# Filler matmuls on the tensor engine between the end of attention and the first token gathers

A Trainium2 kernel in raw Bass, reviewed for correctness before it was run.

## The reference

~~~python
import numpy as np
import jax
import jax.numpy as jnp
def _softmax(x, axis=-1):
    return jax.nn.softmax(x, axis=axis)
def _gelu(x):
    return jax.nn.gelu(x, approximate=True)
def _silu(x):
    return jax.nn.silu(x)
def _sigmoid(x):
    return jax.nn.sigmoid(x)
def _layernorm(x, axis=-1, eps=1e-05):
    m = jnp.mean(x, axis=axis, keepdims=True)
    v = jnp.var(x, axis=axis, keepdims=True)
    return (x - m) / jnp.sqrt(v + eps)
def _scatter_add(tgt, idx, src, axis=0):
    return tgt.at[idx].add(src)
def _segment_sum(src, seg, n):
    return jax.ops.segment_sum(src, seg, n)
kernel_name = 'mk_vit_tower_cls_d1_tok_img1024_r4_31ead9'
def setup_inputs(seed: int=0):
    np.random.seed(seed)
    _w = jnp.asarray
    def _rec_inputs():
        import jax
        import jax.numpy as jnp
        _rk = jax.random.key(seed)
        x = -0.00016672 + 0.999947 * jax.random.normal(jax.random.fold_in(_rk, 1), (16, 3, 96, 96), jnp.float32)
        cls_tok = 0.02 * jax.random.normal(jax.random.fold_in(_rk, 5), (1, 1, 256), jnp.float32)
        return (x, cls_tok)
    x, cls_tok = _rec_inputs()
    def _L0_tok_setup():
        import jax, jax.numpy as jnp
        import numpy as np
        B, C, H, W = (64, 3, 96, 96)
        P = 16
        HP, WP = (H // P, W // P)
        N = HP * WP
        F = C * P * P
        D = 256
        key = jax.random.key(seed)
        k1, k2, k3, k4, k5 = jax.random.split(key, 5)
        data = jax.random.normal(k1, (B, C, H, W), dtype=jnp.float32)
        lim = 1.0 / np.sqrt(F)
        W_lin = jax.random.uniform(k2, (D, F), minval=-lim, maxval=lim, dtype=jnp.float32)
        b_lin = jax.random.uniform(k3, (D,), minval=-lim, maxval=lim, dtype=jnp.float32)
        class_token = jax.random.normal(k4, (1, 1, D), dtype=jnp.float32)
        position_embeddings = jax.random.normal(k5, (1, N + 1, D), dtype=jnp.float32)
        return {'data': data, 'W_lin': W_lin, 'b_lin': b_lin, 'class_token': class_token, 'position_embeddings': position_embeddings}
    _L0_tok_all = _L0_tok_setup()
    _L0_tok_in = {k: v for k, v in _L0_tok_all.items() if k in ('W_lin', 'b_lin', 'class_token', 'position_embeddings')}
    del _L0_tok_all
    def _L0_attn_setup():
        import jax, jax.numpy as jnp
        import numpy as np
        B, T, EMB, HEADS = (4, 512, 256, 16)
        CHUNK = EMB // HEADS
        key = jax.random.key(seed)
        kx, kq, kk, kv, ku = jax.random.split(key, 5)
        s = CHUNK ** (-0.5)
        return {'x': jax.random.normal(kx, (B, T, EMB), jnp.float32), 'Wq': jax.random.normal(kq, (CHUNK, CHUNK), jnp.float32) * s, 'Wk': jax.random.normal(kk, (CHUNK, CHUNK), jnp.float32) * s, 'Wv': jax.random.normal(kv, (CHUNK, CHUNK), jnp.float32) * s, 'Wu': jax.random.normal(ku, (EMB, EMB), jnp.float32) * EMB ** (-0.5), 'bu': jnp.zeros((EMB,), jnp.float32)}
    _L0_attn_all = _L0_attn_setup()
    _L0_attn_in = {k: v for k, v in _L0_attn_all.items() if k in ('Wq', 'Wk', 'Wv', 'Wu', 'bu')}
    del _L0_attn_all
    def _L0_ffn_setup():
        import jax, jax.numpy as jnp
        import numpy as np
        DIM = 256
        NUM_EXPERTS = 8
        HIDDEN = 1024
        CAP_FACTOR = 2.0
        B, S = (4, 512)
        key = jax.random.key(seed)
        ks = jax.random.split(key, 6)
        scale_r = 1.0 / np.sqrt(DIM)
        scale_1 = 1.0 / np.sqrt(DIM)
        scale_2 = 1.0 / np.sqrt(HIDDEN)
        return {'x': jax.random.normal(ks[0], (B, S, DIM), dtype=jnp.float32), 'router_w': jax.random.uniform(ks[1], (NUM_EXPERTS, DIM), jnp.float32, -scale_r, scale_r), 'w1': jax.random.uniform(ks[2], (NUM_EXPERTS, DIM, HIDDEN), jnp.float32, -scale_1, scale_1), 'b1': jax.random.uniform(ks[3], (NUM_EXPERTS, HIDDEN), jnp.float32, -scale_1, scale_1), 'w2': jax.random.uniform(ks[4], (NUM_EXPERTS, HIDDEN, DIM), jnp.float32, -scale_2, scale_2), 'b2': jax.random.uniform(ks[5], (NUM_EXPERTS, DIM), jnp.float32, -scale_2, scale_2)}
    _L0_ffn_all = _L0_ffn_setup()
    _L0_ffn_in = {k: v for k, v in _L0_ffn_all.items() if k in ('router_w', 'w1', 'b1', 'w2', 'b2')}
    del _L0_ffn_all
    return {'x': x, 'cls_tok': cls_tok, 'L0_tok_W_lin': _L0_tok_in['W_lin'], 'L0_tok_b_lin': _L0_tok_in['b_lin'], 'L0_tok_class_token': _L0_tok_in['class_token'], 'L0_tok_position_embeddings': _L0_tok_in['position_embeddings'], 'L0_attn_Wq': _L0_attn_in['Wq'], 'L0_attn_Wk': _L0_attn_in['Wk'], 'L0_attn_Wv': _L0_attn_in['Wv'], 'L0_attn_Wu': _L0_attn_in['Wu'], 'L0_attn_bu': _L0_attn_in['bu'], 'L0_ffn_router_w': _L0_ffn_in['router_w'], 'L0_ffn_w1': _L0_ffn_in['w1'], 'L0_ffn_b1': _L0_ffn_in['b1'], 'L0_ffn_w2': _L0_ffn_in['w2'], 'L0_ffn_b2': _L0_ffn_in['b2']}
def reference(x, cls_tok, L0_tok_W_lin, L0_tok_b_lin, L0_tok_class_token, L0_tok_position_embeddings, L0_attn_Wq, L0_attn_Wk, L0_attn_Wv, L0_attn_Wu, L0_attn_bu, L0_ffn_router_w, L0_ffn_w1, L0_ffn_b1, L0_ffn_w2, L0_ffn_b2):
    import jax
    import jax.numpy as jnp
    def _L0_tok_ref(data, W_lin, b_lin, class_token, position_embeddings):
        import jax, jax.numpy as jnp
        import numpy as np
        B, C, H, W = (64, 3, 96, 96)
        P = 16
        HP, WP = (H // P, W // P)
        N = HP * WP
        F = C * P * P
        D = 256
        b = data.shape[0]
        x = data.reshape(b, C, HP, P, WP, P)
        x = x.transpose(0, 2, 4, 1, 3, 5).reshape(b, N, F)
        x = jnp.einsum('bnf,df->bnd', x, W_lin) + b_lin
        cls = jnp.broadcast_to(class_token, (b, 1, D))
        out = jnp.concatenate([cls, x], axis=1) + position_embeddings
        return out
    def _L0_attn_ref(x, Wq, Wk, Wv, Wu, bu):
        import jax, jax.numpy as jnp
        import numpy as np
        B, T, EMB, HEADS = (4, 512, 256, 16)
        CHUNK = EMB // HEADS
        b, t, d = x.shape
        h = HEADS
        c = d // h
        xh = x.reshape(b, t, h, c)
        scale = d ** (-0.25)
        q = jnp.einsum('bthc,oc->btho', xh, Wq) * scale
        k = jnp.einsum('bthc,oc->btho', xh, Wk) * scale
        v = jnp.einsum('bthc,oc->btho', xh, Wv)
        scores = jnp.einsum('bihc,bjhc->bhij', q, k)
        i = jnp.arange(t)[:, None]
        j = jnp.arange(t)[None, :]
        scores = jnp.where(j > i, -jnp.inf, scores)
        attn = jax.nn.softmax(scores, axis=-1)
        y = jnp.einsum('bhij,bjhc->bihc', attn, v).reshape(b, t, d)
        return y @ Wu.T + bu
    def _L0_ffn_ref(x, router_w, w1, b1, w2, b2):
        import jax, jax.numpy as jnp
        import numpy as np
        DIM = 256
        NUM_EXPERTS = 8
        HIDDEN = 1024
        CAP_FACTOR = 2.0
        B, S = (4, 512)
        Bz, Sz, Dz = x.shape
        E = router_w.shape[0]
        capacity = max(1, int(Sz * CAP_FACTOR / E) + 1)
        scores = jax.nn.softmax(jnp.einsum('bsd,ed->bse', x, router_w), axis=-1)
        scores_t = jnp.swapaxes(scores, 1, 2)
        gate_vals, sel_idx = jax.lax.top_k(scores_t, capacity)
        b_idx = jnp.arange(Bz)[:, None, None]
        tokens = x[b_idx, sel_idx]
        h = jnp.einsum('becd,edh->bech', tokens, w1) + b1[None, :, None, :]
        h = jax.nn.gelu(h, approximate=False)
        y = jnp.einsum('bech,ehd->becd', h, w2) + b2[None, :, None, :]
        gated = y * gate_vals[..., None]
        out = jnp.zeros_like(x).at[b_idx, sel_idx].add(gated)
        return out
    h = _L0_tok_ref(x, L0_tok_W_lin, L0_tok_b_lin, L0_tok_class_token, L0_tok_position_embeddings)
    h = jnp.concatenate([jnp.broadcast_to(cls_tok, (h.shape[0], 1, h.shape[2])), h], axis=1)
    h = h + _L0_attn_ref(_layernorm(h, axis=-1), L0_attn_Wq, L0_attn_Wk, L0_attn_Wv, L0_attn_Wu, L0_attn_bu)
    h = h + _L0_ffn_ref(_layernorm(h, axis=-1), L0_ffn_router_w, L0_ffn_w1, L0_ffn_b1, L0_ffn_w2, L0_ffn_b2)
    return h
_drawn_inputs = setup_inputs
def setup_inputs(seed=0):
    import zlib
    import numpy as np
    out = dict(_drawn_inputs(seed))
    spreads = {'L0_attn_bu': (0.0, 0.1)}
    factors = {'L0_ffn_b1': 8.0, 'L0_ffn_b2': 8.0}
    for name, (base, spread) in spreads.items():
        noise = np.random.default_rng([zlib.crc32(name.encode()), seed]).standard_normal(out[name].shape)
        drawn = base * np.exp(spread * noise) if base else spread * noise
        out[name] = jnp.asarray(drawn.astype(out[name].dtype))
    for name, factor in factors.items():
        out[name] = (out[name] * factor).astype(out[name].dtype)
    return out
~~~

## The kernel before

This version passed the check below.

Parts that the change does not touch are left out, as marked.

~~~python
from contextlib import ExitStack
import concourse.bass as bass
from concourse import mybir
B, C_IN, IMG, PATCH = 16, 3, 96, 16
D, HEADS, HC = 256, 16, 16
NPATCH = (IMG // PATCH) ** 2
S = NPATCH + 2
TOK = B * S
F = C_IN * PATCH * PATCH
KF = F // 128
E, HID = 8, 1024
NH = HID // 128
CAP = max(1, int(S * 2.0 / E) + 1)
SLOTS = B * CAP
GB = 3
GT = GB * S
G = -(-B // GB)
GTP = G * GT
PAIRS = B // 2
UNITS = G // 2
QW = 64
POS = 18
TRIPLES = POS // 3
VC = HC + 1
NBUF = 4
MASKED = -1e30
WARM, WARM_UP = 512, 2
SETS = ((0, G // 2), (G // 2, G))
SET_ROWS = [(min(b * GB, B) - a * GB) * E for a, b in SETS]
SLOTS_A = SETS[0][1] * GB * CAP
C_ID, C_KM, C_M3, C_PAT, C_ZM, C_D38, C_LM, C_E8, C_I64 = 0, 128, 132, 148, 178, 181, 219, 231, 239
C_CM = C_I64 + 64
C_END = C_CM + 8 * S
# ... lines 34 to 41 left out
def tower(nc, xp, wl, rows_a, rows_b, bd, wu, bu, rw, w1, b1, w2, b2, consts, out):
    fp32, bf16 = mybir.dt.float32, mybir.dt.bfloat16
    ALU, ACT, AX = mybir.AluOpType, mybir.ActivationFunctionType, mybir.AxisListType
    with ExitStack() as ctx:
        def sb(name, shape, dt=fp32):
            return ctx.enter_context(nc.sbuf_tensor(name, shape, dt))
        def sem(name):
            return ctx.enter_context(nc.semaphore(name))
        const = sb("const", [128, C_END])
        ident = const[:, C_ID:C_ID + 128]
        constb = sb("constb", [128, C_END - C_E8], bf16)
        e8b = constb[:, 0:8]
# ... lines 54 to 116 left out
        bank = [ctx.enter_context(nc.psum_tensor(f"bank{i}", [128, 512], fp32)) for i in range(8)]
        S_BANK, V_BANK, P_BANK, Y_BANK = (0, 1), 2, (3, 4), 5
        WARM_BANK = 0
        PATCH_BANK = (6, 7, 6, 7, 6, 7)
        T_BANK = ((2, 3, 4, 5, 6, 7), (7, 7, 7, 1, 6, 7))
        Q_BANK, K_BANK = (0, 6, 6), (1, 7, 7)
        O_BANK = (6, 6, 6, 6, 6, 7)
        LOGIT_BANK, LOGIT_COL = (7, 5), 256
        ROUTE_BANK = 2
        GATHER_BANK = (0, 1, 3, 6, 2, 5)
        F1_BANK, F2_BANK = (0, 1, 3, 4), (2, 5)
        GATE_BANK = (7, 6, 7)
        YQ_BANK = ((5, 6) * (G // 2), (0, 1, 3, 4, 6, 7))
        SC_BANK = ((2, 7) * (G // 2), (2, 5, 0, 1, 2, 5))
# ... lines 131 to 348 left out
        def _(dve):
# ... lines 350 to 491 left out
            TOPK_STEPS = 10
# ... lines 493 to 503 left out
                dve.wait_ge(topk_done, TOPK_STEPS * k + 2)
                nc.vector.max(top[r, k, 1, :], rv2[r, k, :]).then_inc(topk_done, 1)
            def compare_with_least(k):
                r = slice(0, SET_ROWS[k])
                least = top[r, k, 1, CAP - 9:CAP - 8]
                dve.wait_ge(topk_done, TOPK_STEPS * k + 3)
                nc.vector.tensor_scalar(isgt[r, k, :], bank[ROUTE_BANK][r, 0:S], least, 0.0, ALU.is_gt, ALU.add,
                                        accum_out=ngt[r, k:k + 1]).then_inc(topk_done, 1)
                nc.vector.tensor_scalar(iseq[r, k, :], bank[ROUTE_BANK][r, 0:S], least, None,
                                        ALU.is_equal).then_inc(topk_done, 1)
            def rank_equals(k):
                r = slice(0, SET_ROWS[k])
                dve.wait_ge(topk_done, TOPK_STEPS * k + 5)
                nc.vector.tensor_tensor_scan(ceq[r, k, :], iseq[r, k, :], iseq[r, k, :], ngt[r, k:k + 1], ALU.add,
                                             ALU.bypass).then_inc(topk_done, 1)
            def equals_that_fit(k):
                r = slice(0, SET_ROWS[k])
                dve.wait_ge(topk_done, TOPK_STEPS * k + 6)
                nc.vector.scalar_tensor_tensor(fits[r, k, :], ceq[r, k, :], float(CAP), iseq[r, k, :], ALU.is_le,
                                               ALU.mult).then_inc(topk_done, 1)
            def count_picked(k):
                r = slice(0, SET_ROWS[k])
                dve.wait_ge(topk_done, TOPK_STEPS * k + 7)
                nc.vector.tensor_tensor_scan(cpick[r, k, :], fits[r, k, :], isgt[r, k, :], 0.0, ALU.add,
                                             ALU.add).then_inc(topk_done, 1)
                nc.vector.tensor_tensor(picked[r, k, :], fits[r, k, :], isgt[r, k, :], ALU.add).then_inc(topk_done, 1)
            def slot_numbers(k):
                r = slice(0, SET_ROWS[k])
                dve.wait_ge(topk_done, TOPK_STEPS * k + 9)
                nc.vector.tensor_tensor(slot[r, k, :], cpick[r, k, :], picked[r, k, :], ALU.mult).then_inc(topk_done, 1)
            def spread_slots(k):
                a, b = SETS[k]
                r, n, nb = slice(0, SET_ROWS[k]), SET_ROWS[k], SET_ROWS[k] // E
                dve.wait_ge(topk_done, TOPK_STEPS * k + 10)
                nc.vector.tensor_tensor(lall[r, a * GB:a * GB + nb, :], slot[r, k, :].unsqueeze(1).to_broadcast([n, nb, S]),
                                        const[r, C_LM:C_LM + nb].unsqueeze(2).to_broadcast([n, nb, S]),
                                        ALU.mult).then_inc(lall_done, 1)
            def select(g):
                k = 0 if g < SETS[0][1] else 1
                dve.wait_ge(slot_ps, k + 1)
                n, m, c0 = rows(g), pics(g) * CAP, (g - SETS[k][0]) * E
                nc.vector.tensor_tensor(sel[0:n, g, 0:E * m].rearrange("p (e s) -> p e s", e=E),
                                        bank[ROUTE_BANK][0:n, c0:c0 + E].unsqueeze(2).to_broadcast([n, E, m]),
                                        const[0:n, C_PAT:C_PAT + m].unsqueeze(1).to_broadcast([n, E, m]),
                                        ALU.is_equal).then_inc(sel_done, 1)
            def take_tokens(g):
                dve.wait_ge(gather_ps, g + 1)
                n = pics(g) * CAP
                nc.vector.tensor_copy(tokT[:, :, :, g * GB * CAP:g * GB * CAP + n],
                                      bank[GATHER_BANK[g]][:, 0:2 * E * n].rearrange("p (c e s) -> p c e s", c=2, e=E)
                                      ).then_inc(gather_dve, 1)
            def take_gates(r):
                dve.wait_ge(sgt_ps, r + 1)
                for k in range(4):
                    q, g = k // 2, 2 * r + k % 2
                    n, m = rows(g), 4 * pics(g) * CAP
                    last = nc.vector.tensor_copy(sgT[0:m, q, g, 0:n], bank[GATE_BANK[r]][0:m, k * GT:k * GT + n])
                last.then_inc(sgt_done, 1)
            nc.vector.memset(shared[:, 0:WARM], 0.0).then_inc(warm_ready, 1)
            norm_stats(0, 0)
            norm_stats(1, 0)
            norm_apply(0, 0)
            norm_stats(2, 0)
            norm_apply(1, 0)
            norm_apply(2, 0)
            norm_stats(3, 0)
            norm_apply(3, 0)
            norm_stats(4, 0)
            spread_k(0)
            take_v(0)
            norm_apply(4, 0)
            norm_stats(5, 0)
            subtract_max(0)
            norm_apply(5, 0)
            take_v(1)
            spread_k(1)
            subtract_max(1)
            divide(0)
            take_v(2)
            subtract_max(2)
            divide(1)
            take_v(3)
            spread_k(2)
            for p in range(3, 7):
                subtract_max(p)
                divide(p - 1)
                if p >= 4:
                    norm_apply(p - 4, 1)
                take_v(p + 1)
                if p < 6:
                    norm_stats(p - 3, 1)
            subtract_max(7)
            router_max(0)
            weight_sums(6)
            router_shift(0)
            divide_y(6)
            router_sum(0)
            add_rows(3, 1)
            router_reciprocal(0)
            row_stats(3, 1)
            router_columns(0)
            mean_var(3, 1)
            router_divide(0)
            best_eight(0)
            var_eps(3, 1)
            without_best_eight(0)
            next_eight(0)
            compare_with_least(0)
            weight_sums(7)
            rank_equals(0)
            divide_y(7)
            equals_that_fit(0)
            newton_square(3, 1)
            count_picked(0)
            newton_factor(3, 1)
            slot_numbers(0)
            newton_apply(3, 1)
            spread_slots(0)
            normalise(3, 1)
            add_rows(4, 1)
            select(0)
            row_stats(4, 1)
            select(1)
            mean_var(4, 1)
            select(2)
            var_eps(4, 1)
            add_rows(5, 1)
            row_stats(5, 1)
            newton_square(4, 1)
            mean_var(5, 1)
            newton_factor(4, 1)
            var_eps(5, 1)
            newton_apply(4, 1)
            normalise(4, 1)
            newton_square(5, 1)
            newton_factor(5, 1)
            newton_apply(5, 1)
            normalise(5, 1)
            take_tokens(1)
            router_max(1)
            router_shift(1)
            router_sum(1)
            router_reciprocal(1)
            router_columns(1)
            router_divide(1)
            best_eight(1)
            without_best_eight(1)
            next_eight(1)
            compare_with_least(1)
            rank_equals(1)
            equals_that_fit(1)
            count_picked(1)
            slot_numbers(1)
            spread_slots(1)
            select(3)
            select(4)
            select(5)
            take_gates(0)
            take_tokens(3)
            take_tokens(5)
            take_gates(1)
            take_gates(2)
            def take_ye(e):
                for c in range(2):
                    dve.wait_ge(f2_ps, 2 * e + c + 1)
                    bias = b2s[:, 2 * e + c:2 * e + c + 1]
                    full, m, w = (G - 1) * GB * CAP, GB * CAP, pics(G - 1) * CAP
                    nc.vector.tensor_scalar(
                        yeT[:, c, e // 4, 0:4 * full].rearrange("p (g e s) -> p g e s", g=G - 1, e=4)[:, :, e % 4, :],
                        bank[F2_BANK[c]][:, 0:full].rearrange("p (g s) -> p g s", s=m), bias, None, ALU.add)
                    nc.vector.tensor_scalar(yeT[:, c, e // 4, 4 * full + e % 4 * w:4 * full + (e % 4 + 1) * w],
                                            bank[F2_BANK[c]][:, full:SLOTS], bias, None, ALU.add).then_inc(ye_done, 1)
            def add_out(q, g):
                n = rows(g)
                dve.wait_ge(sc_ps, q * G + g + 1)
                if q == 1:
                    dve.wait_ge(ob_done, g + 1)
                nc.vector.tensor_tensor(ob[0:n, g, :], bank[SC_BANK[q][g]][0:n, 0:D],
                                        (h if q == 0 else ob)[0:n, g, :], ALU.add).then_inc(ob_done, 1)
            dve.wait_ge(in_b, 32)
            for e in range(E):
                if e == 4:
                    for g in range(G + 2):
                        if g < G:
                            dve.wait_ge(yq_ps, g + 1)
                            n = 4 * pics(g) * CAP
                            nc.vector.tensor_copy(yq[0:n, g, :], bank[YQ_BANK[0][g]][0:n, 0:D]).then_inc(yq_dve, 1)
                        if g >= 2:
                            add_out(0, g - 2)
                take_ye(e)
            for g in range(G):
                add_out(1, g)
        @block.tensor
        def _(pe):
            def mm(out_, lhsT, rhs, start=True, stop=True, **kw):
                return nc.tensor.matmul(out_, lhsT, rhs, start=start, stop=stop, **kw)
            def warm_up():
                pe.wait_ge(warm_ready, 1)
                for _ in range(WARM_UP):
                    mm(bank[WARM_BANK][:, 0:WARM], shared[:, 0:128], shared[:, 0:WARM])
            def patches(g):
                n = rows(g)
                pe.wait_ge(in_xp[g], 16)
                if g >= 2:
                    pe.wait_ge(h_done, g - 1)
                x = xps[:, KF * GT * g:KF * GT * g + KF * n].rearrange("p (k t) -> p k t", k=KF)
                for k in range(KF):
                    if g == 0 and k % 2 == 0:
                        pe.wait_ge(in_wl[k // 2], 16)
                    last = mm(bank[PATCH_BANK[g]][0:n, 0:D], x[:, k, :], wls[:, k, :], k == 0, k == KF - 1)
                last.then_inc(patch_done, 1)
            def transpose_rows(g, norm):
                n = rows(g)
                pe.wait_ge(xn_done, norm * G + g + 1)
                if norm == 0:
                    if g == 0:
                        pe.wait_ge(in_const, 16)
                    if g == 4:
                        pe.wait_ge(q_done, 2)
                    if g == 5:
                        pe.wait_ge(k_done, 2)
                elif g == 0:
                    pe.wait_ge(k_done, UNITS)
                elif g < 3:
                    pe.wait_ge(xnt_done, G + g)
                elif g == 3:
                    pe.wait_ge(sub_done, PAIRS)
                else:
                    pe.wait_ge(h_done, G + g + 1)
                for c in range(2):
                    last = mm(bank[T_BANK[norm][g]][:, c * n:c * n + n], xn[0:n, g, c * 128:c * 128 + 128],
                              ident[0:n, 0:n], is_transpose=True)
                last.then_inc(xnt_ps, 1)
            def project(u, which, dst, done):
                n = unit_rows(u)
                t0 = 2 * GT * u
                pe.wait_ge(xnt_done, 2 * u + 2)
                if u == 1:
                    pe.wait_ge(h_done, 5 + which)
                if u == 0:
                    pe.wait_ge(in_bd, 16)
                for c in range(2):
                    last = mm(bank[dst][:, c * n:c * n + n], bds[:, which, :], xnT[:, c, t0:t0 + n])
                last.then_inc(done, 1)
            def project_q(u):
                project(u, 0, Q_BANK[u], q_ps)
            def project_k(u):
                project(u, 1, K_BANK[u], k_ps)
            def values(p):
                pe.wait_ge(xnt_done, min(G, (2 * p + 1) // GB + 1))
                if p >= 1:
                    pe.wait_ge(vb_done, p)
                for b in range(2):
                    dst = bank[V_BANK][0:GT, b * D:b * D + D].rearrange("p (f c r) -> p c f r", f=2, c=2)
                    for c in range(2):
                        last = mm(dst[:, c, :, :], xn3[:, c, 2 * p + b, :], bds[:, 2, :])
                last.then_inc(v_ps, 1)
            def scores(p):
                if p == 0:
                    pe.wait_ge(constb_ready, 1)
                else:
                    pe.wait_ge(sub_done, p)
                u = 2 * p // (2 * GB)
                pe.wait_ge(q_done, u + 1)
                pe.wait_ge(km_done, 4 * (u + 1))
                for f in range(2):
                    for b in range(2):
                        mm(bank[S_BANK[f]][64 * b:64 * b + 64, 0:8 * S], id64b[64 * f:64 * f + S, :],
                           causalb[64 * f:64 * f + S, :], True, False, skip_group_check=True)
                for c in range(2):
                    for f in range(2):
                        for b in range(2):
                            t = (2 * p + b) * S
                            last = mm(bank[S_BANK[f]][64 * b:64 * b + 64, 4 * S * c:4 * S * (c + 1)],
                                      qT[64 * f:64 * f + 64, c, 2 * p + b, :], km[64 * f:64 * f + 64, c, :, t:t + S],
                                      False, c == 1, skip_group_check=True)
                last.then_inc(s_ps, 1)
            def transpose_weights(p):
                pe.wait_ge(exp_done, p + 1)
                if p == 0:
                    pe.wait_ge(empty_heads_ready, 1)
                    pe.wait_ge(xnt_done, 3)
                else:
                    pe.wait_ge(pt_done, 2 * p)
                for t in range(TRIPLES):
                    last = mm(bank[P_BANK[t // 4]][0:GT, 128 * (t % 4):128 * (t % 4) + 128],
                              pr[:, p % 2, 3 * t:3 * t + 3, :], ident, is_transpose=True)
                last.then_inc(pt_ps, 1)
            def weigh_values(p):
                pe.wait_ge(pt_done, 2 * p + 2)
                pe.wait_ge(vb_done, p + 1)
                if p == 0:
                    pe.wait_ge(ones_ready, 1)
                    pe.wait_ge(xnt_done, 4)
                else:
                    pe.wait_ge(yt_done, p)
                for t in range(TRIPLES):
                    m = min(3, HEADS - 3 * t)
                    for b in range(2):
                        last = mm(bank[Y_BANK][64 * b:64 * b + 64, 3 * t * VC:(3 * t + m) * VC],
                                  pT[0:GT, p % 2, t, 64 * b:64 * b + 64], vb[0:GT, p % 2, b, 3 * t:3 * t + m, :])
                last.then_inc(pv_ps, 1)
            def transpose_y(p):
                pe.wait_ge(y_done, p + 1)
                for c in range(2):
                    last = mm(bank[Y_BANK][:, c * 128:c * 128 + 128], ys[:, p % 2, 8 * c:8 * c + 8, :], ident,
                              is_transpose=True)
                last.then_inc(yt_ps, 1)
            def attention_out(g):
                n = rows(g)
                if g == 0:
                    pe.wait_ge(in_wu, 16)
                    pe.wait_ge(q_done, UNITS)
                elif g < 5:
                    pe.wait_ge(h_done, G + g)
                else:
                    pe.wait_ge(lsh_done, 1)
                pe.wait_ge(yt_done, pair_needs(g))
                for c in range(2):
                    last = mm(bank[O_BANK[g]][0:n, 0:D], yT[:, c, g * GT:g * GT + n], wus[:, c, :], c == 0, c == 1)
                last.then_inc(o_ps, 1)
            def route(g):
                k = 0 if g < SETS[0][1] else 1
                pe.wait_ge(xnt_done, G + g + 1)
                if g == 0:
                    pe.wait_ge(in_rw, 16)
                if g == G - 1:
                    pe.wait_ge(xnT_pad_ready, 1)
                c0 = LOGIT_COL + (g - SETS[k][0]) * E
                for c in range(2):
                    last = mm(bank[LOGIT_BANK[k]][0:GT, c0:c0 + E], xnT[:, c, g * GT:g * GT + GT], rws[:, c, :],
                              c == 0, c == 1)
                last.then_inc(logit_ps, 1)
            def spread_router(k):
                a, b = SETS[k]
                pe.wait_ge(z_done, k + 1)
                pe.wait_ge(vb_done, PAIRS)
                if k == 1:
                    pe.wait_ge(sel_done, a)
                for g in range(a, b):
                    last = mm(bank[ROUTE_BANK][0:SET_ROWS[k], 0:S], zr[0:rows(g), g, 0:SET_ROWS[k]],
                              const[0:rows(g), C_D38:C_D38 + S], g == a, g == b - 1)
                last.then_inc(route_ps, 1)
            def slots_back(k):
                a, b = SETS[k]
                pe.wait_ge(lall_done, k + 1)
                for g in range(a, b):
                    m = pics(g)
                    last = mm(bank[ROUTE_BANK][0:rows(g), (g - a) * E:(g - a + 1) * E],
                              lall[0:SET_ROWS[k], GB * g:GB * g + m, :], e8b[0:SET_ROWS[k], :])
                last.then_inc(slot_ps, 1)
            def gather(g):
                n, m = rows(g), pics(g) * CAP
                pe.wait_ge(sel_done, g + 1)
                if g == 1:
                    pe.wait_ge(xnt_done, G + 4)
                if g == 2:
                    pe.wait_ge(pt_done, 2 * PAIRS)
                if g == 3:
                    pe.wait_ge(xnt_done, G + 5)
                if g == 4:
                    pe.wait_ge(sel_done, G)
                if g == 5:
                    pe.wait_ge(lsh_done, 2)
                for c in range(2):
                    last = mm(bank[GATHER_BANK[g]][:, c * E * m:c * E * m + E * m], xn[0:n, g, c * 128:c * 128 + 128],
                              sel[0:n, g, 0:E * m])
                last.then_inc(gather_ps, 1)
            chunks = [0]
            def chunk1(e, c, a, b):
                i = chunks[0]
                chunks[0] += 1
                if i >= 4:
                    pe.wait_ge(gelu_done, i - 3)
                for k in range(2):
                    last = mm(bank[F1_BANK[i % 4]][:, 0:b - a], w1s[:, e % NBUF, k, c * 128:c * 128 + 128],
                              tokT[:, k, e, a:b], k == 0, k == 1)
                last.then_inc(f1_ps, 1)
            def layer2(e):
                pe.wait_ge(in_w2[e % NBUF], 16 * (e // NBUF + 1))
                pe.wait_ge(gelu_done, f1_count(e))
                if e == 4:
                    pe.wait_ge(ob_done, G - 1)
                for c in range(2):
                    if e >= 1:
                        pe.wait_ge(ye_done, 2 * e - 1 + c)
                    for k in range(NH):
                        last = mm(bank[F2_BANK[c]][:, 0:SLOTS], w2s[:, e % NBUF, k, c * 128:c * 128 + 128],
                                  gT[:, e % 2, k, :], k == 0, k == NH - 1)
                    last.then_inc(f2_ps, 1)
            def transpose_gates(r):
                if r == 0:
                    pe.wait_ge(h_done, 2 * G)
                    pe.wait_ge(xnt_done, 2 * G)
                if r == 1:
                    pe.wait_ge(gather_dve, 2)
                if r == 2:
                    pe.wait_ge(sgt_done, 1)
                for k in range(4):
                    q, g = k // 2, 2 * r + k % 2
                    n, m = rows(g), pics(g) * CAP
                    pe.wait_ge(selg_done, g + 1)
                    last = mm(bank[GATE_BANK[r]][0:4 * m, k * GT:k * GT + n], selg[0:n, g, 4 * q * m:4 * (q + 1) * m],
                              ident[0:n, 0:n], is_transpose=True)
                last.then_inc(sgt_ps, 1)
            def transpose_ye(q, g, c):
                m = pics(g) * CAP
                return mm(bank[YQ_BANK[q][g]][0:4 * m, c * 128:c * 128 + 128],
                          yeT[:, c, q, 4 * g * GB * CAP:4 * g * GB * CAP + 4 * m], ident, is_transpose=True)
            def scatter(q, g):
                n, m = rows(g), 4 * pics(g) * CAP
                mm(bank[SC_BANK[q][g]][0:n, 0:D], sgT[0:m, q, g, 0:n], yq[0:m, g, :]).then_inc(sc_ps, 1)
            warm_up()
            patches(0)
            patches(1)
            patches(2)
            transpose_rows(0, 0)
            patches(3)
            transpose_rows(1, 0)
            patches(4)
            project_q(0)
            project_k(0)
            transpose_rows(2, 0)
            transpose_rows(3, 0)
            values(0)
            patches(5)
            scores(0)
            values(1)
            project_q(1)
            project_k(1)
            transpose_weights(0)
            scores(1)
            weigh_values(0)
            values(2)
            transpose_rows(4, 0)
            transpose_y(0)
            transpose_weights(1)
            transpose_rows(5, 0)
            scores(2)
            weigh_values(1)
            values(3)
            project_q(2)
            project_k(2)
            transpose_y(1)
            transpose_weights(2)
            for p in range(3, 7):
                scores(p)
                weigh_values(p - 1)
                if p >= 5:
                    route(p - 5)
                values(p + 1)
                transpose_y(p - 1)
                transpose_weights(p)
                if p >= 4:
                    transpose_rows(p - 4, 1)
                if p < 6:
                    attention_out(p - 3)
            scores(7)
            route(2)
            weigh_values(6)
            attention_out(3)
            transpose_weights(7)
            transpose_y(6)
            spread_router(0)
            weigh_values(7)
            transpose_y(7)
            attention_out(4)
            slots_back(0)
            attention_out(5)
            transpose_rows(3, 1)
            gather(0)
            route(3)
            gather(1)
            transpose_rows(4, 1)
            gather(2)
            transpose_rows(5, 1)
            route(4)
            route(5)
            pe.wait_ge(in_w1[0], 16)
            pe.wait_ge(gather_act, 2)
            pe.wait_ge(gather_dve, 1)
            for c in range(4):
                chunk1(0, c, 0, SLOTS_A)
            spread_router(1)
            for c in range(4, NH):
                chunk1(0, c, 0, SLOTS_A)
            slots_back(1)
            transpose_gates(0)
            gather(3)
            gather(4)
            gather(5)
            transpose_gates(1)
            transpose_gates(2)
            pe.wait_ge(in_w1[1], 16)
            pe.wait_ge(gather_act, 3)
            pe.wait_ge(gather_dve, 3)
            for c in range(NH):
                chunk1(0, c, SLOTS_A, SLOTS)
                chunk1(1, c, 0, SLOTS)
            for e in range(E):
                if 1 <= e < E - 1:
                    pe.wait_ge(in_w1[(e + 1) % NBUF], 16 * ((e + 1) // NBUF + 1))
                    for c in range(NH):
                        chunk1(e + 1, c, 0, SLOTS)
                        if e == 4 and c == 0:
                            pe.wait_ge(sgt_done, 3)
                            pe.wait_ge(ye_done, 8)
                        if e == 4 and 2 <= c < G + 2:
                            pe.wait_ge(yq_dve, c - 1)
                            if c >= 4:
                                pe.wait_ge(ob_done, c - 3)
                            scatter(0, c - 2)
                        if e == 4 and c < G:
                            if c >= 2:
                                pe.wait_ge(yq_dve, c - 1)
                            transpose_ye(0, c, 0)
                            transpose_ye(0, c, 1).then_inc(yq_ps, 1)
                layer2(e)
            pe.wait_ge(gelu_done, f1_count(E - 1))
            pe.wait_ge(ob_done, G)
            pe.wait_ge(ye_done, 2 * E - 1)
            for g in range(G):
                transpose_ye(1, g, 0)
            pe.wait_ge(ye_done, 2 * E)
            for g in range(G):
                transpose_ye(1, g, 1).then_inc(yq_ps, 1)
            for g in range(G):
                pe.wait_ge(yq_act, max(g + 1, 3 if g >= 2 else 0))
                if g >= 4:
                    pe.wait_ge(ob_done, G + g - 3)
                scatter(1, g)
def shape_constants():
    import numpy as np
    c = np.zeros((128, C_END), np.float32)
    p = np.arange(128)
    c[:, C_ID:C_ID + 128] = np.eye(128)
    for m in range(4):
        c[:, C_KM + m] = 0.25 * ((p % 64) // HC == m)
    for i in range(HEADS):
        c[:, C_M3 + i] = p // S == i % 3
    for b in range(GB):
        for s in range(CAP):
            c[:, C_PAT + b * CAP + s] = np.where(p // S == b, s + 1, -1)
        c[:, C_ZM + b] = p // S == b
    for s in range(S):
        c[:, C_D38 + s] = p % S == s
    for b in range(SETS[0][1] * GB):
        c[:, C_LM + b] = p // E == b
    for e in range(E):
        c[:, C_E8 + e] = p % E == e
    for r in (0, 64):
        for i in range(S):
            c[r + i, C_I64 + i] = 1
    for r in (0, 64):
        for i in range(S):
            for hd in range(8):
                c[r + i, C_CM + hd * S + i + 1:C_CM + hd * S + S] = MASKED
    return c
def kernel(x, cls_tok, L0_tok_W_lin, L0_tok_b_lin, L0_tok_class_token, L0_tok_position_embeddings, L0_attn_Wq,
           L0_attn_Wk, L0_attn_Wv, L0_attn_Wu, L0_attn_bu, L0_ffn_router_w, L0_ffn_w1, L0_ffn_b1, L0_ffn_w2,
           L0_ffn_b2):
    import numpy as np
    import concourse.bacc as bacc
    from concourse.bass_utils import run_bass_kernel_spmd
    a = lambda v: np.ascontiguousarray(np.asarray(v))
    side = IMG // PATCH
    xf = a(x).reshape(B, C_IN, side, PATCH, side, PATCH).transpose(1, 3, 5, 0, 2, 4).reshape(F, B, NPATCH)
    xt = np.zeros((F, B, S), np.float32)
    xt[:, :, 2:] = xf
    xt = xt.reshape(KF, 128, TOK)
    xp = np.concatenate([xt[:, :, g * GT:g * GT + rows(g)].transpose(1, 0, 2).reshape(128, -1) for g in range(G)], axis=1)
    wl = a(L0_tok_W_lin).T.reshape(KF, 128, D).transpose(1, 0, 2)
    one_a = np.concatenate([a(cls_tok).reshape(1, D), a(L0_tok_position_embeddings).reshape(S - 1, D)])
    one_b = np.concatenate([np.zeros((1, D), np.float32), a(L0_tok_class_token).reshape(1, D),
                            np.repeat(a(L0_tok_b_lin).reshape(1, D), NPATCH, axis=0)])
    rows_a, rows_b = (np.resize(v, (128, D)) for v in (one_a, one_b))
    bd = np.zeros((128, 3, 128), np.float32)
    for w, m in enumerate((L0_attn_Wq, L0_attn_Wk, L0_attn_Wv)):
        for i in range(128 // HC):
            bd[i * HC:(i + 1) * HC, w, i * HC:(i + 1) * HC] = a(m).T
    wu = a(L0_attn_Wu).T.reshape(2, 128, D).transpose(1, 0, 2)
    bu = np.repeat(a(L0_attn_bu).reshape(1, D), 128, axis=0)
    rw = a(L0_ffn_router_w).T.reshape(2, 128, E).transpose(1, 0, 2)
    w1 = a(L0_ffn_w1).reshape(E, 2, 128, HID).transpose(0, 2, 1, 3)
    b1 = a(L0_ffn_b1).reshape(E * NH, 128).T
    w2 = a(L0_ffn_w2).reshape(E, NH, 128, D).transpose(0, 2, 1, 3)
    b2 = a(L0_ffn_b2).reshape(E * 2, 128).T
    arrays = dict(xp=xp, wl=wl, rows_a=rows_a, rows_b=rows_b, bd=bd, wu=wu, bu=bu, rw=rw, w1=w1, b1=b1, w2=w2, b2=b2,
                  consts=shape_constants())
    arrays = {f"{n}_dram": np.ascontiguousarray(v) for n, v in arrays.items()}
    nc = bacc.Bacc("TRN2", target_bir_lowering=False, num_devices=1)
    args = [nc.dram_tensor(n, v.shape, mybir.dt.float32, kind="ExternalInput").ap() for n, v in arrays.items()]
    out = nc.dram_tensor("out_dram", (TOK, D), mybir.dt.float32, kind="ExternalOutput").ap()
    tower(nc, *args, out)
    r = run_bass_kernel_spmd(nc, [arrays], core_ids=[0])
    return r.results[0]["out_dram"].reshape(B, S, D)
~~~

## The change

The change adds `keep_warm(n)`, which issues n dummy 128x128 matmuls of the identity into `bank[WARM_BANK]`, a bank the kernel already uses for its initial warm-up. Calls are placed where the PE would otherwise wait on the vector and scalar engines: around `spread_router(0)`, around pair 7's weighing of values and transposition of y, and after `gather(1)`. The aim is to keep the PE clock from being throttled before the dense expert matmuls. The results are never read.

~~~diff
--- before.py
+++ after.py
@@ -700,8 +700,11 @@
             def warm_up():
                 pe.wait_ge(warm_ready, 1)
                 for _ in range(WARM_UP):
                     mm(bank[WARM_BANK][:, 0:WARM], shared[:, 0:128], shared[:, 0:WARM])
+            def keep_warm(n):
+                for _ in range(n):
+                    mm(bank[WARM_BANK][:, 0:128], ident, ident)
             def patches(g):
                 n = rows(g)
                 pe.wait_ge(in_xp[g], 16)
                 if g >= 2:
@@ -963,18 +966,22 @@
             weigh_values(6)
             attention_out(3)
             transpose_weights(7)
             transpose_y(6)
+            keep_warm(2)
             spread_router(0)
             weigh_values(7)
+            keep_warm(4)
             transpose_y(7)
+            keep_warm(2)
             attention_out(4)
             slots_back(0)
             attention_out(5)
             transpose_rows(3, 1)
             gather(0)
             route(3)
             gather(1)
+            keep_warm(2)
             transpose_rows(4, 1)
             gather(2)
             transpose_rows(5, 1)
             route(4)
~~~

## The check

The check is the build for the chip, then a run in the instruction-level simulator with its race detector on. The run must end, and the outputs must be finite and agree with the reference within bounds. The ways it can end:

A. it passes
B. a data race: two accesses to the same memory (SBUF, PSUM or DRAM) that nothing orders, a PSUM bank conflict among them
C. a semaphore race: a wait that different increments can meet, or an increment or clear that is not ordered with a wait and can change what the wait sees
D. deadlock or hang: instructions wait on each other for ever, whether the build finds the cycle, the simulator stops, or the run times out
E. NaN or inf turns up in an output or on the way
F. wrong values: finite, but they differ from the reference by more than the check allows
G. a read of memory that was never written or still holds another tile's data, or an access out of bounds
H. the build refuses the kernel: no space, an operand or instruction that the hardware rules do not allow, or a check of the builder such as low-precision accumulation
I. the chip stops the program with an error

## The review, before the run

The new code writes only columns 0:128 of bank 0 on all 128 partitions, and reads only `ident`. The question at each call site is what bank 0 holds and who may still read it.

**Users of bank 0 in this phase.**
- `S_BANK = (0, 1)`: scores, read by `subtract_max` on DVE.
- `GATHER_BANK = (0, 1, 3, 6, 2, 5)`: `gather(0)`.
- `F1_BANK = (0, 1, 3, 4)`: the first expert layer, later.

**First three call sites (2, 4 and 2 matmuls).** The last content is `scores(7)`. PE has passed `transpose_weights(7)`, which does `pe.wait_ge(exp_done, p + 1)`, so 8. The exponentials of pair 7 consume what `subtract_max(7)` produced, so its read of banks 0 and 1 should be ordered before these writes. The ACT code is not shown, but `scores(p)` frees the bank on `sub_done` alone, which fits exp reading SBUF. `gather(0)` comes later on the same PE queue and overwrites with `start=True`. These sites look safe.

**Fourth call site: `gather(1)`, `keep_warm(2)`, `transpose_rows(4, 1)`.** This place deserves the least trust.
- Here S = 38, so CAP = int(9.5) + 1 = 10, and m = 3 * 10 = 30. `gather(0)` writes 2 * E * m = 480 columns of bank 0.
- Columns 0:128 hold chunk c = 0 of experts 0 to 3 and the first 8 slots of expert 4. These are live tokens.
- DVE takes groups 1, 3 and 5. Group 0 therefore belongs to ACT, counted by `gather_act`.
- The first PE wait on `gather_act` is `pe.wait_ge(gather_act, 2)` before `chunk1(0, ...)`, well after this `keep_warm(2)`. In the old code that wait protected the reuse of bank 0 by `F1_BANK[0]`.

**Could anything between `gather(0)` and `keep_warm(2)` order the ACT read?**
- `route(3)` and `gather(1)` wait for `xnt_done >= G + 4 = 10`. That is the evacuation of `transpose_rows(3, 1)` from bank 1, issued on PE before `gather(0)`. The natural ACT order copies it first and takes group 0's tokens afterwards. Only the opposite order would close the gap.
- `gather(1)` waits for `sel_done >= 2`. Between `select(0)` and `select(1)` DVE runs only `row_stats(4, 1)`, which has no visible reason to wait on ACT's token copy.
- `keep_warm` has no wait of its own.

So a PE write and an ACT read of the same PSUM bytes have no happens-before edge. The Trainium skill's PSUM page also says that a TensorE write and a ScalarE read in one bank and quadrant at the same time is a collision, whatever the columns.

**Would the values show it?** The ACT copy of 480 PSUM columns takes roughly 0.5 us. `gather(1)` streams 480 fp32 columns and may also wait for `select(1)`. In simulated time ACT has probably finished before the dummy matmuls land, so `tokT` could well be right. The race detector looks at ordering rather than luck, so it should report the pair first. If ACT were late, experts 0 to 4 would receive identity columns as tokens.

**Other checks.**
- Semaphores: `keep_warm` neither increments nor waits, so no count changes. No deadlock and no semaphore race.
- Operands: fp32, 128 output columns, one bank. `ident` was waited for by `in_const` in `transpose_rows(0, 0)`. Legal and initialised.
- Accumulation groups: each dummy is `start=True, stop=True`. No accumulating group is open in bank 0 at any call site. The `ROUTE_BANK` group of `spread_router(0)` is in bank 2 and is not interleaved.
- Numerics: finite identity products, never consumed unless the race is lost.

The repair would be a bank with no live reader at that point, or `pe.wait_ge(gather_act, 1)` before the fourth call.

Chances: A 8%, B 84%, C 1%, D 1%, E 1%, F 3%, G 1%, H 1%, I 0%.

Forecast: B.

## The result

The version failed with a data race.

~~~text
PsumBankConflict: PSUM bank conflict (core 0): Activation READ(bank0) and the earlier PE WRITE(bank0) both use PSUM bank 0, partitions 0-31, and nothing orders them: the earlier instruction is PE instruction #398 and engine Activation is only synchronized with PE instructions through #392. Two engines may not access one 2048-byte PSUM bank within the same 32-partition quadrant at the same time, reads included and whether or not their bytes overlap (here partitions 0-127 on PE and 0-127 on Activation): the bank is one single-ported RAM per partition and the hardware does not arbitrate. On trn2 the NEFF runs to completion and NRT reports TRAINIUM_NC_ERROR_TYPE_PSUM_COLLISION (NRT_EXEC_COMPLETED_WITH_ERR, code 1004), a colliding read can return corrupted data and a colliding Activation or DVE write is mostly dropped; measured for every pairing of a PE write, an Activation read or write and a DVE read or write in one block, clean across quadrants and across banks. Order the two with a semaphore wait, or put them on different banks. (neuron-cc's scheduler fences such pairs, in a pass concourse does not run; Tile serializes the accesses to each PSUM bank.)
Prior Instruction I-1587 :  PE Matmult out=[dt.float32@bank0_set:[[512, 128], [1, 128]]] in=[dt.float32@const_set:[[607, 128], [1, 128]], dt.float32@const_set:[[607, 128], [1, 128]]] start_tensor_calc=True stop_tensor_calc=True tile_size=(128, 128) tile_position=(0, 0) 
Current Instruction I-311 : ACT Activation wait:S[gather_ps]>=1 out=[dt.float32@tokT_set:[[2560, 128], [160, 16], [1, 30]]] in=[dt.float32@bank0_set:[[512, 128], [1, 480]], 0, 1, 0] func=ActivationFunctionType.Copy  update:S[gather_act]++1
~~~

## The repair

A later version passed the same check. Against the failing version:

~~~diff
--- before.py
+++ after.py
@@ -695,21 +695,21 @@
                 add_out(1, g)
         @block.tensor
         def _(pe):
             def mm(out_, lhsT, rhs, start=True, stop=True, **kw):
                 return nc.tensor.matmul(out_, lhsT, rhs, start=start, stop=stop, **kw)
             def warm_up():
                 pe.wait_ge(warm_ready, 1)
                 for _ in range(WARM_UP):
                     mm(bank[WARM_BANK][:, 0:WARM], shared[:, 0:128], shared[:, 0:WARM])
-            def keep_warm(n):
+            def keep_warm(n, free):
                 for _ in range(n):
-                    mm(bank[WARM_BANK][:, 0:128], ident, ident)
+                    mm(bank[free][:, 0:128], ident, ident)
             def patches(g):
                 n = rows(g)
                 pe.wait_ge(in_xp[g], 16)
                 if g >= 2:
                     pe.wait_ge(h_done, g - 1)
                 x = xps[:, KF * GT * g:KF * GT * g + KF * n].rearrange("p (k t) -> p k t", k=KF)
                 for k in range(KF):
                     if g == 0 and k % 2 == 0:
                         pe.wait_ge(in_wl[k // 2], 16)
@@ -961,32 +961,32 @@
                     transpose_rows(p - 4, 1)
                 if p < 6:
                     attention_out(p - 3)
             scores(7)
             route(2)
             weigh_values(6)
             attention_out(3)
             transpose_weights(7)
             transpose_y(6)
-            keep_warm(2)
+            keep_warm(2, S_BANK[0])
             spread_router(0)
             weigh_values(7)
-            keep_warm(4)
+            keep_warm(4, P_BANK[1])
             transpose_y(7)
-            keep_warm(2)
+            keep_warm(2, P_BANK[1])
             attention_out(4)
             slots_back(0)
             attention_out(5)
             transpose_rows(3, 1)
             gather(0)
             route(3)
             gather(1)
-            keep_warm(2)
+            keep_warm(2, P_BANK[1])
             transpose_rows(4, 1)
             gather(2)
             transpose_rows(5, 1)
             route(4)
             route(5)
             pe.wait_ge(in_w1[0], 16)
             pe.wait_ge(gather_act, 2)
             pe.wait_ge(gather_dve, 1)
             for c in range(4):
~~~

## Why

**The fault.** `keep_warm` writes a bank fixed in its own body, `mm(bank[WARM_BANK][:, 0:128], ident, ident)`, with `WARM_BANK = 0`, and it has no wait. Its fourth call, `keep_warm(2)` after `gather(1)`, falls where bank 0 holds live data. `GATHER_BANK = (0, 1, 3, 6, 2, 5)` puts group 0's tokens there. With `CAP` = 10 and m = 30, `gather(0)` fills 2 * 8 * 30 = 480 columns.

**How the message arises.** The ACT instruction reads those 480 columns into `tokT`, waits for `S[gather_ps]>=1` and increments `gather_act`. That wait is met by the last matmul of `gather(0)`, so it orders ACT only after PE work up to that point.

The numbers agree. If that matmul is #392, two matmuls of `route(3)`, two of `gather(1)` and two dummies end at #398, the second dummy. The count takes matmuls only. Even without it, the call is fixed: the earlier three calls precede `gather(0)` on the PE queue, so ACT's wait already covers them. Only the fourth call writes bank 0 with `const` as both operands after `gather(0)`.

The other direction is open as well. PE's first wait on `gather_act` is `pe.wait_ge(gather_act, 2)`, shortly before `chunk1(0, c, 0, SLOTS_A)`. In the old code that was soon enough, because `chunk1` was the next writer of bank 0. The change added a writer above the wait.

**The overwritten data.** The dummies cover columns 0:128, which are feature chunk 0 of experts 0 to 3 (120 columns) and of 8 slots of expert 4. The tool names the PE write as the earlier access, so a late ACT copy would put identity columns into `tokT`.

**The repair.** `keep_warm(n, free)` with `mm(bank[free][:, 0:128], ident, ident)` lets each call name its bank. The line that removes the reported conflict is the fourth call, now `keep_warm(2, P_BANK[1])`, which is bank 4.

Bank 4 is free there. Its last contents that another engine reads are triples 4 and 5 of `transpose_weights(7)`, and `weigh_values(7)` passes `pt_done` >= 16 before it. None of `gather`, `route`, `attention_out`, `transpose_rows` or `spread_router` uses bank 4 here. Its next writer is `chunk1`, on the same PE queue. The fourth call no longer shares a bank with the copy, so both the collision and the overwriting are cured, not hidden.

**Lines not tied to this message.** The first call stays on bank 0 as `S_BANK[0]`, and the repaired version passed with it there. Bank 4 would not do at that point, because `weigh_values(7)` and its wait on `pt_done` come later. The second and third calls moved to bank 4. By the printed code bank 0 would have served them too: they follow the first call and precede `gather(0)`, and nothing reads the dummies. No run that moves only the fourth call is shown.

**Not settled.** The run stopped at this message, so no output values are shown. Why ACT was later than the dummies depends on ACT code that is left out.

## On a chip

Yes, it can do harm. The Trainium skill's PSUM page says that a TensorE write and a ScalarE read at once in one bank and quadrant raise a collision error (status 1004) and that the reads mostly return wrong data; the tool message gives the same status and says that a colliding read can return corrupted data. If the dummies land before the copy without overlapping it, the code shows identity columns going into `tokT` with no error; no chip run is shown.

## The review in hindsight

The review was right, in letter and in place. The deciding step was to ask at each call what bank 0 held. It found `gather(0)`'s 480 columns at the fourth call, then saw that the first PE wait on `gather_act` stands below that call. The message confirms the reader, the bank and the missing edge.

One guess went the wrong way: "In simulated time ACT has probably finished before the dummy matmuls land". The tool lists the PE write as the earlier access and the ACT read as the current one. The guess compared the length of the copy with the PE work in between, and left out how late ACT might start. The review had itself supposed that ACT evacuates `transpose_rows(3, 1)` before it takes group 0's tokens, but `route(3)` on PE waits for that evacuation too, so it alone does not explain the order. The forecast did not rest on that guess.

The review's first remedy, a bank with no live reader, is the one adopted; no run with its `pe.wait_ge(gather_act, 1)` is shown.

## What to carry to other kernels

Filler work that throws its result away is still a writer: at each call, list what its PSUM bank holds and which engine has yet to read it. When a new writer goes into a queue, find the wait that guarded the next reuse of that bank and see whether the new instruction stands above or below it. A bank that is free at one call may be live at another, so choose it per call, as the repair does with bank 0 for the first call and bank 4 for the rest.
